# A change to a kernel

A Trainium2 kernel in Tile. Each change is traced through the code before it is run; then its result is given, and at the end why.

## The kernel

This version passes the check below. Parts that the changes do not touch are left out, as marked.

~~~python
from contextlib import ExitStack
import concourse.bass as bass
import concourse.tile as tile
from concourse import mybir
F32 = mybir.dt.float32
F32R = mybir.dt.float32r
BF16 = mybir.dt.bfloat16
I32 = mybir.dt.int32
AF = mybir.ActivationFunctionType
OP = mybir.AluOpType
AX = mybir.AxisListType
ET = mybir.EngineType
ds = bass.ds
PSUM = bass.MemoryType.PSUM
DRAM = bass.MemoryType.DRAM
P = 128
S = 14
D = 256
H = 4
F = 64
ZW = H * (F + 1)
ZR = ZW + H
WX = D + 2 * H + 1
EW = 3 * H // 2 + 1
LN_EPS = 1e-5
BN_EPS = 1e-5
SLOPE = 0.01
NEG = -1000.0
BIG = 1e30
# ... lines 30 to 36 stand in the diff
XTB = 4
FIRST = 384
CH = 512
IN_RANGE = "the value is an id of a node, which the kinds of inputs bound"
def dram_view(ap, offset, dims):
    return bass.AP(tensor=ap.tensor, offset=ap.offset + offset, ap=dims)
def group_starts(nsub):
    return list(range(0, nsub, S)) + [nsub]
def gnn(ctx, tc, io, N, E):
    nc = tc.nc
    NSUB = -(-E // P)
    gs = group_starts(NSUB)
    G = len(gs) - 1
    KT = max(1, sum(t >= NSUB - 24 for t in gs[1:-1]))
    GU = NSUB // S
    GB = min(XB_FROM, G)
    NB = -(-N // P)
    NW = (NB + 1) * P
# ... lines 55 to 59 left out
    const = ctx.enter_context(tc.tile_pool(name="const", bufs=1))
    dram = ctx.enter_context(tc.tile_pool(name="dram", bufs=1, space=DRAM))
# ... lines 62 to 66 left out
    dl_tab = dram.tile([NSUB, P], BF16, name="dl_tab")
    nc.scalar.preload_act_table_set("natural_log_exp_and_others")
    src_sb = const.tile([P, NSUB], I32, name="src_sb")
# ... lines 70 to 79 left out
    ident = consts[:, :P]
# ... lines 81 to 100 left out
    dloc = const.tile([P, NSUB], F32, name="dloc")
    pen_f = const.tile([P, NSUB + 1], F32, name="pen_f")
# ... lines 103 to 108 left out
    def minus_first(out, dst_i, firsts):
        k = firsts.shape[1]
        w = dst_i.shape[1]
# ... lines 112 to 120 left out
    def order(r, pool):
        c0, c1, _ = parts[r]
# ... lines 123 to 133 left out
    w1_sb = const.tile([P, 2, D], F32, name="w1_sb")
    w2_sb = const.tile([P, 2, D], F32, name="w2_sb")
    cols = const.tile([P, 4, 2], F32, name="cols")
    b1_c, b2_c, ga_c, bt_c = (cols[:, i, :] for i in range(4))
# ... lines 138 to 148 left out
    keep0 = const.tile([P, G], F32, name="keep0")
# ... lines 150 to 156 left out
    def load_rest():
        if G > 1:
            nc.sync.dma_start(src_sb[:, n0:], io["src_p"][:, n0:])
        nc.scalar.dma_start(w1_sb, io["W1"].rearrange("(k p) f -> p k f", p=P))
        nc.scalar.dma_start(w2_sb, io["W2"].rearrange("(k p) f -> p k f", p=P))
        nc.scalar.dma_start(cols, io["cols"].rearrange("p (a c) -> p a c", c=2))
        nc.scalar.dma_start(ope, io["eps"].partition_broadcast(P))
    def places_rest():
# ... lines 165 to 174 left out
        nc.vector.memset(keep0, 0.0)
        if G > 1:
            nc.vector.tensor_tensor(keep0[:, :G - 1], last[:, :G - 1], first[:, 1:], op=OP.is_equal)
        nc.vector.tensor_tensor(whole0, last, first, op=OP.is_equal)
        nc.vector.tensor_mul(whole0, whole0, keep0)
        nc.vector.tensor_sub(nbs, last, first)
        nc.vector.tensor_scalar(span_i, nbs[:1], float(P - 1), 0.0, op0=OP.min, op1=OP.max)
        nc.vector.memset(nbs, float(N))
        if G > 1:
            nc.vector.tensor_copy(nbs[:, :G - 1], first[:, 1:])
# ... lines 185 to 191 stand in the diff
        v0 = 2 * len(parts)
        dg = wk.tile([P, G], F32, tag="hw", name="dg")
        if G > 1:
            nc.vector.tensor_sub(dg[:, :G - 1], first[:, 1:], first[:, :G - 1])
            nc.vector.tensor_scalar(dg[:, :G - 1], dg[:, :G - 1], float(P), None, op0=OP.is_gt)
            nc.vector.tensor_reduce(vio[:, v0:v0 + 1], dg[:, :G - 1], axis=AX.X, op=OP.max)
        if G > KT:
            nc.vector.tensor_scalar(vio[:, v0 + 1:v0 + 2], first[:, G - KT - 1:G - KT], float(N - P), None,
                                    op0=OP.is_gt)
        nc.vector.tensor_scalar(vio[:, v0 + 2:v0 + 3], first[:, G - 1:], float(N - P), None, op0=OP.is_lt)
        nc.vector.tensor_scalar(dg[:, :G], nbs, float(P), None, op0=OP.is_gt)
        nc.vector.tensor_reduce(vio[:, v0 + 3:v0 + 4], dg[:, :G], axis=AX.X, op=OP.max)
# ... lines 204 to 214 stand in the diff
                nc.vector.tensor_reduce(wc[:, k, D + a * H:D + (a + 1) * H],
                                        ws.rearrange("p (h f) -> p h f", h=H), axis=AX.X, op=OP.add)
        yield
        ones_m = wk.tile([P, P], F32, tag="mk", name="ones_m")
        nc.vector.memset(ones_m, 1.0 / D)
        nc.vector.memset(wc[:, :, WX - 1:], 1.0 / D)
        pm = psum.tile([P, WX - 1], F32, tag="pt", name="pm")
        for k in range(2):
            nc.tensor.matmul(pm, ones_m, wc[:, k, :WX - 1], start=(k == 0), stop=(k == 1))
        yield
        for k in range(2):
            nc.vector.tensor_sub(wc[:, k, :WX - 1], wc[:, k, :WX - 1], pm)
        pv = psum.tile([1, 1], F32, tag="pt", name="pv")
        nc.tensor.matmul(pv, vsum, ones_m[:, :1], start=True, stop=True)
        yield
        tf = wk.tile([1, 1], F32, tag="vsum", name="tf")
        nc.vector.tensor_scalar(tf, pv, 0.0, None, op0=OP.is_gt)
        nc.vector.tensor_copy(trips, tf)
    def break_columns():
        h = NSUB // 2
        for c0, c1 in ((1, h), (h, NSUB)):
            nc.vector.tensor_tensor(pen_f[:, c0:c1], dloc[:, c0:c1], dloc[:, c0 - 1:c1 - 1], op=OP.not_equal)
            nc.vector.tensor_scalar(pen_f[:, c0:c1], pen_f[:, c0:c1], -BIG, None, op0=OP.mult)
            yield
        nc.vector.memset(pen_f[:, :GU * S].rearrange("p (g s) -> p g s", s=S)[:, :, 0], -BIG)
        for g in range(GU, G):
            nc.vector.memset(pen_f[:, gs[g]:gs[g] + 1], -BIG)
        nc.vector.memset(pen_f[:, NSUB:], -BIG)
    def break_rows(psum, wk):
        gi = wk.tile([P, 2], I32, tag="gi", name="gi", bufs=1)
        nc.vector.memset(gi, -(1 << 20))
        nc.sync.dma_start(gi[:G, :1], io["gfl"][:G].unsqueeze(1))
        if G > 1:
            nc.sync.dma_start(gi[1:G, 1:], io["gfl"][G:2 * G - 1].unsqueeze(1))
        fl = wk.tile([P, 2, G], F32, tag="fl", name="fl", bufs=1)
        whole = dloc[:, :GU * S].rearrange("p (g s) -> p g s", s=S)
        for c, e in ((0, 0), (1, S - 1)):
            nc.vector.tensor_copy(fl[:, c, :GU], whole[:, :, e])
            for g in range(GU, G):
                t = gs[g] if c == 0 else gs[g + 1] - 1
                nc.vector.tensor_copy(fl[:, c, g:g + 1], dloc[:, t:t + 1])
        pr = psum.tile([P, 2, P], F32, tag="pt", name="pr")
        for c in range(2):
            nc.tensor.transpose(pr[:G, c, :], fl[:, c, :], ident)
        yield
        gf2 = wk.tile([P, 2], F32, tag="gf2", name="gf2", bufs=1)
        nc.vector.tensor_copy(gf2, gi)
        fx = wk.tile([P, P + 1], F32, tag="fx", name="fx", bufs=1)
        lx = wk.tile([P, P + 1], F32, tag="lx", name="lx", bufs=1)
        nc.vector.memset(fx[:G, P:], BIG)
        nc.vector.tensor_copy(fx[:G, :P], pr[:G, 0])
        nc.vector.tensor_sub(lx[:G, :1], gf2[:G, 1:], gf2[:G, :1])
        nc.vector.tensor_copy(lx[:G, 1:], pr[:G, 1])
        yield
        pen = wk.tile([P, 3, P + 1], F32, tag="pen", name="pen", bufs=1)
        nc.vector.memset(pen[:G], 0.0)
        nc.vector.tensor_tensor(pen[:G, 0], fx[:G], lx[:G], op=OP.not_equal)
        nc.vector.tensor_tensor(pen[:G, 1, :P], lx[:G, 1:], lx[:G, :P], op=OP.not_equal)
        nc.vector.tensor_tensor(pen[:G, 2, :P], fx[:G, 1:], fx[:G, :P], op=OP.not_equal)
        nc.vector.tensor_scalar(pen[:G], pen[:G], -BIG, None, op0=OP.mult)
        nc.sync.dma_start(pen_tab, pen[:G].rearrange("g a p -> g (a p)"))
    def place_rows(t0, psum, wk):
        w = min(P, NSUB - t0)
        pr = psum.tile([P, P], F32, tag="pt", name="pr2")
        nc.tensor.transpose(pr[:w], dloc[:, t0:t0 + w], ident)
        yield
        yield
        pb = wk.tile([P, P], BF16, tag="pb", name="pb")
        nc.scalar.copy(pb[:w], pr[:w])
        nc.sync.dma_start(dl_tab[t0:t0 + w], pb[:w])
    def rsqrt_steps(out, var, tmp):
        nc.scalar.activation(out, var, AF.Ln, bias=eps_c)
# ... lines 287 to 295 left out
    def weave(*steps):
        todo = list(steps)
        while todo:
            todo = [s_ for s_ in todo if next(s_, True) is None]
    def rsqrt(*args):
        weave(rsqrt_steps(*args))
    def split3(out, v, pool):
        r = pool.tile(list(v.shape), F32, tag="split", name="split_r")
# ... lines 304 to 307 left out
    def rows_of(hw, psum, tag):
        p = psum.tile([P, D], F32, tag=tag, name="rows")
        for k in range(2):
            nc.tensor.transpose(p[:, k * P:(k + 1) * P], hw[:, k], ident)
        return p
    def finish(o, ag, h, rstd, pool):
        for _ in finish_steps(o, ag, h, rstd, pool):
            pass
    def finish_steps(o, ag, h, rstd, pool):
        den = ag[:, :, F]
# ... lines 318 to 322 left out
        nc.vector.tensor_tensor(t.rearrange("p (h f) -> p h f", f=F), ag[:, :, :F],
# ... lines 324 to 332 left out
        next(steps)
# ... lines 334 to 336 left out
        nc.scalar.activation(o, t, AF.Identity, bias=rs[:, 1:], scale=rs[:, :1])
    stage = ExitStack()
    tab = stage.enter_context(tc.tile_pool(name="tab", bufs=1))
    h2T = tab.tile([P, 2, NW], F32, name="h2T")
    eap = stage.enter_context(tc.tile_pool(name="eap", bufs=3))
    cuts = [0] + [min(c0, NB * P) for c0 in range(FIRST, NB * P + CH, CH)]
    if cuts[-1] - cuts[-2] > P:
# ... lines 344 to 376 stand in the diff
            nc.vector.tensor_scalar(mk, iota_r, nbs[:, g:g + 1], None, op0=OP.is_lt)
            pm = pool.tile([P, 2, P], F32, tag="pmk", name="pmk")
            for m in range(2):
                nc.vector.scalar_tensor_tensor(pm[:, m], p2[:, m], 1.0, mk, op0=OP.mult, op1=OP.mult,
                                               accum_out=g_sum[:, m, g:g + 1])
            nc.vector.tensor_scalar(g_mean[:, :, g], g_sum[:, :, g], rnb[:, g:g + 1], None, op0=OP.mult)
            for m in range(2):
                nc.vector.scalar_tensor_tensor(pm[:, m], mk, g_mean[:, m, g:g + 1], pm[:, m],
                                               op0=OP.mult, op1=OP.subtract)
                nc.scalar.activation(pm[:, m], pm[:, m], AF.Square, accum_out=g_sq[:, m, g:g + 1])
        return part
    def edge_messages(early, width, src_cols, ea, pool, gp, pe):
        xg = gp.tile([P, 2, D], F32, tag="xg", name="xg")
# ... lines 390 to 393 left out
        pt = pe.tile([P, 2, D], F32, tag="pe", name="pt")
        if early:
            nc.tensor.matmul(pt[:, :width], ones3, bias3[:, :width], start=True, stop=False)
        for i in range(width):
            nc.tensor.matmul(pt[:, i, :], ea(i), we_sb, start=not early, stop=(not early or i == width - 1))
        tt = pool.tile([P, 2, D], F32, tag="tt", name="tt")
        nc.vector.tensor_add(tt[:, :width], pt[:, :width], xg[:, :width])
        return tt
# ... lines 402 to 404 left out
    def merge(*args):
        for _ in merge_steps(*args):
            pass
    def merge_steps(m, v, s_, m_, q_, n_, total, d):
        w = m_.shape[2]
# ... lines 410 to 421 left out
    def stats_early(pool, wk):
        for k, w in (("es", SE), ("em", SE), ("eq", SE), ("dif", SE)):
# ... lines 424 to 426 left out
        if SG > 0:
# ... lines 428 to 432 left out
            yield from merge_steps(ST["em"][:, :, 0], ST["eq"][:, :, 0], g_sum[:, :, :SG], g_mean[:, :, :SG], g_sq[:, :, :SG],
                  nbs[:, :SG], rn, wk.tile([P, D], F32, tag="dif", name="dif", bufs=1)[:, :2 * SG].rearrange("p (m g) -> p m g", m=2))
            nc.vector.tensor_scalar(ST["es"][:, :, 0], ST["em"][:, :, 0], en[:, :1], None, op0=OP.mult)
        nc.vector.tensor_copy(en[:, SE - G + SG:], nbs[:, SG:])
    def stats_of_groups(mv, mp):
# ... lines 438 to 440 left out
        merge(mean, var, ST["es"], ST["em"], ST["eq"], ST["en"], 1.0 / N, ST["dif"])
        nc.vector.tensor_scalar(var, var, 1.0 / N, 0.0, op0=OP.mult, op1=OP.max)
        nc.vector.tensor_add(mean, mean, b2_c)
    AHEAD = []
    with ExitStack() as st:
        gp = st.enter_context(tc.tile_pool(name="gp", bufs=11))
        ldp = st.enter_context(tc.tile_pool(name="ldp", bufs=1))
# ... lines 448 to 501 stand in the diff
            xw = wk.tile([P, D], F32, tag="xw", name="xw", bufs=3)
            nc.sync.dma_start(xw, io["x"][ds(base, P)])
            return xw
        def first_table():
            b_bc = be_bc.unsqueeze(1).to_broadcast([P, TB, D])
            whole = N // (TB * P) * TB * P
            todo = [(r0, r0 + TB * P, P, TB) for r0 in range(0, whole, TB * P)]
            for r0 in range(whole, N, P):
                todo.append((r0, min(r0 + P, N), min(P, N - r0), 1))
            loaded = []
            for i in range(len(todo) + LEAD):
                if i < len(todo):
                    a0, a1, n, b = todo[i]
                    if wide and i % (LEAD + 1) == 0:
                        xr = pen_f[:, :TB * D].rearrange("p (b d) -> p b d", b=TB)
                    else:
                        xr = gp.tile([P, TB, D], F32, tag="xr", name="xr", bufs=LEAD + (not wide))
                    xr = xr[:n, :b]
                    nc.sync.dma_start(xr, io["x"][a0:a1].rearrange("(p b) d -> p b d", p=n))
                    loaded.append(xr)
                if i >= LEAD:
                    a0, a1, n, b = todo[i - LEAD]
                    xr = loaded.pop(0)
                    nc.vector.tensor_tensor(xr, xr, b_bc[:n, :b], op=OP.add)
                    nc.sync.dma_start(xb_tab[a0:a1].rearrange("(p b) d -> p b d", p=n), xr)
                yield
        def pieces(g):
            t0, t1 = gs[g], gs[g + 1]
            ea_t = eap.tile([P, SP_], F32, tag="ea", name="ea_t")
            cuts = [0, 2, 8, t1 - t0] if g == 0 else [0, t1 - t0]
            for c0, c1 in zip(cuts, cuts[1:]):
                if c1 > c0:
                    nc.sync.dma_start(ea_t[:, c0 * P:c1 * P], io["eaT"][:, (t0 + c0) * P:(t0 + c1) * P])
            for t in range(t0, t1):
                EA[t] = ea_t[:, (t - t0) * P:(t - t0 + 1) * P]
        def ahead():
            c0 = AHEAD[-1][1] if AHEAD else 0
            c1 = max([c for c in cuts if c0 <= c <= c0 + SP_ // 2], default=c0)
            if c1 > c0:
# ... lines 541 to 543 left out
                AHEAD.append((c0, c1, xa))
        def hot(g):
# ... lines 546 to 551 left out
            for i in range(n):
                nc.scalar.activation(oh[:, i], iota_r, AF.Square, bias=dloc[:, gs[g] + i:gs[g] + i + 1], scale=-1.0)
# ... lines 554 to 556 left out
            for c0, c1 in ((0, h), (h, n)):
                if c1 > c0:
                    nc.scalar.activation(oh[:, c0:c1], oh[:, c0:c1].bitcast(F32), AF.Relu, bias=1.0, scale=-2.0)
                yield
        def zeros():
            for c0 in range(0, NW, 640):
                nc.scalar.copy(h2T[:, :, c0:min(c0 + 640, NW)], nil.to_broadcast([P, 2, min(640, NW - c0)]))
                yield
        pairs_ = [(g, j0, min(2, gs[g + 1] - gs[g] - j0)) for g in range(G) for j0 in range(0, gs[g + 1] - gs[g], 2)]
        EA, OH, ACC, XW = {}, {}, {}, {}
        early = stats_early(stat, wk)
        PT, XG, HL = {}, {}, {}
        def fetch(k):
            g, j0, w = pairs_[k]
            XG[k] = gp.tile([P, 2, D], F32, tag="xg", name="xg")
# ... lines 572 to 576 left out
        def features(k):
            g, j0, w = pairs_[k]
            pt = PT[k] = pe.tile([P, 2, D], F32, tag="pe", name="pt")
            if g < GB:
                nc.tensor.matmul(pt[:, :w], ones3, bias3[:, :w], start=True, stop=False)
            for i in range(w):
                nc.tensor.matmul(pt[:, i, :], EA.pop(gs[g] + j0 + i), we_sb, start=not g < GB, stop=(not g < GB or i == w - 1))
        def sums(k):
            g, j0, w = pairs_[k]
            nc.vector.tensor_add(PT[k][:, :w], PT[k][:, :w], XG.pop(k)[:, :w])
# ... lines 587 to 590 left out
        def lower(k):
            g, j0, w = pairs_[k]
            nc.vector.scalar_tensor_tensor(HL[k][:, :w, 1], PT.pop(k)[:, :w], 0.0, HL[k][:, :w, 0].bitcast(F32),
                                           op0=OP.max, op1=OP.subtract)
        def add_up(k):
            g, j0, w = pairs_[k]
            n = gs[g + 1] - gs[g]
            if j0 == 0:
                ACC[g] = pg.tile([P, 2, D], F32, tag="acc", name="acc")
            hl = HL.pop(k)
            for i in range(w):
                nc.tensor.matmul(ACC[g].rearrange("p a d -> p (a d)"), OH[g][:, j0 + i],
                                 hl[:, i].rearrange("p a d -> p (a d)"), start=(j0 + i == 0), stop=(j0 + i == n - 1))
        K = len(pairs_)
        firsts_ = [k for k in range(K) if pairs_[k][1] == 0]
        lasts_ = [k for k in range(K) if k + 1 == K or pairs_[k + 1][1] == 0]
        TG = max(0, min(G - 3, GB + len(parts) + 2))
        with tc.manual_schedule(engines={ET.DVE, ET.PE, ET.Activation, ET.SP}):
            def run(gen):
                for _ in gen:
                    pass
            run(positions(0, ldp))
            pieces(0)
            bias_rows(gp.tile([P, TB * D], F32, tag="xr", name="row", bufs=LEAD + (not wide)))
            run(hot(0))
            load_rest()
            XW[0] = window(0)
            if G > 1:
                pieces(1)
# ... lines 620 to 626 stand in the diff
                features(f)
            def step(queue):
                while queue:
                    if next(queue[0], True) is None:
# ... lines 631 to 651 stand in the diff
                        pieces(g + 2)
                    else:
                        ahead()
                    if g + 1 < G:
                        XW[g + 1] = window(g + 1)
                    if g == GB - 1:
                        while step(rest):
                            pass
                j = k - firsts_[g] if k < K else 99
                if k + LOOK < K:
                    fetch(k + LOOK)
                if k < K:
                    sums(k)
                    upper(k)
                    if 1 <= k:
# ... lines 667 to 679 stand in the diff
                    run(fill)
                elif 2 <= k < 31 and k % 3:
                    next(fill, None)
                if j >= 1 and k >= 3:
# ... lines 684 to 695 stand in the diff
                    step(rest)
                if g >= GB:
                    step(checks)
                if k < K and g == TG and pairs_[k][1] == 0:
                    while step(side):
# ... lines 701 to 717 stand in the diff
    if "h2T" in io:
        nc.sync.dma_start(io["h2T"].rearrange("(k p) n -> p k n", p=P), h2T)
    def middle(h2T, stats, ahead=()):
        with ExitStack() as st:
            mp = st.enter_context(tc.tile_pool(name="mp", bufs=1))
            BB = CH // P
            yp = st.enter_context(tc.tile_pool(name="yp", bufs=2))
            zp = st.enter_context(tc.tile_pool(name="zp", bufs=1))
            sm = st.enter_context(tc.tile_pool(name="sm", bufs=3))
            pz = st.enter_context(tc.tile_pool(name="pz", bufs=4, space=PSUM))
# ... lines 728 to 739 left out
            late = [ci for ci, (c0, c1) in enumerate(cs) if not any(a0 <= c0 and c1 <= a1 for a0, a1, _ in ahead)]
# ... lines 741 to 745 left out
            for ci, (c0, c1) in enumerate(cs):
# ... lines 747 to 749 left out
            def relus(ci, k):
# ... lines 751 to 753 left out
                nc.scalar.activation(M["hn", ci][:, k, :c1 - c0], h2T[:, k, c0:c1], AF.Relu,
                                     bias=sh[:, k:k + 1], scale=sc[:, k:k + 1])
            def add_x(ci):
                c0, c1 = cs[ci]
                hn = M["hn", ci][:, :, :c1 - c0]
                nc.vector.tensor_tensor(hn, hn, M.pop(("xt", ci)), op=OP.add)
# ... lines 760 to 773 left out
            def products(ci):
                c0, c1 = cs[ci]
                hn, sq = M.pop(("hn", ci)), M.pop(("sq", ci))
                qs = M["out", ci] = []
                for b in range((c1 - c0) // P):
                    if b % 2 == 0:
                        qs.append(pz.tile([P, 2, 4 * P], F32, tag="pz", name="q"))
# ... lines 781 to 786 left out
            def tables_out(ci):
                c0, c1 = cs[ci]
                nb = (c1 - c0) // P
                qs = M.pop(("out", ci))
                two = [(q, j, min(2, nb - j)) for j, q in zip(range(0, nb, 2), qs)]
                mm = sm.tile([P, BB, 2], F32, tag="mm", name="mm")
                for q, j, n in two:
# ... lines 794 to 801 left out
                next(steps)
# ... lines 803 to 805 left out
                for q, j, n in two:
# ... lines 807 to 829 left out
            with tc.manual_schedule(engines={ET.DVE, ET.PE, ET.Activation, ET.SP}):
# ... lines 831 to 843 left out
                for i in range(nch + 3):
                    d = iter(tables_out(i - 3)) if 0 <= i - 3 < nch else iter(())
                    at(relus, i, 0)
                    next(d, None)
# ... lines 848 to 854 left out
                    next(d, None)
# ... lines 856 to 858 left out
                    if i in late and todo:
                        load(todo.pop(0))
# ... lines 861 to 864 left out
    rest_.enter_context(tc.manual_schedule(engines={ET.DVE, ET.PE, ET.Activation, ET.SP}))
    middle(h2T, stats_of_groups, AHEAD)
    stage.close()
    with ExitStack() as st:
        one = st.enter_context(tc.tile_pool(name="one2", bufs=1))
        ring = one.tile([P, RING * S, ZR], F32, name="ring")
        ohp = st.enter_context(tc.tile_pool(name="ohp2", bufs=2))
        wk = st.enter_context(tc.tile_pool(name="wk2", bufs=3))
        yp = st.enter_context(tc.tile_pool(name="yp2", bufs=YB))
        ps = st.enter_context(tc.tile_pool(name="ps2", bufs=1, space=PSUM))
        pa = st.enter_context(tc.tile_pool(name="pa2", bufs=2, space=PSUM))
# ... lines 876 to 881 left out
        for i in range(3):
# ... lines 883 to 886 left out
            downs.append(d_)
            ups.append(u_)
        T = {"slot": 0}
# ... lines 890 to 895 left out
        def gather(g):
# ... lines 897 to 900 left out
            for j, t in enumerate(groups(g)):
# ... lines 902 to 905 left out
        def loads(g):
            n = size(g)
            base = nc.values_load(gf_i[:1, g:g + 1], engines=[ET.SP], min_val=0, max_val=N - 1,
                                  skip_runtime_bounds_check_because=IN_RANGE)
# ... lines 910 to 919 left out
        def load_h(g):
            base = nc.values_load(gf_i[:1, g:g + 1], engines=[ET.SP], min_val=0, max_val=N - 1,
                                  skip_runtime_bounds_check_because=IN_RANGE)
            hw = wk.tile([P, 2, P], F32, tag="hw", name="hw2")
# ... lines 924 to 983 left out
        def rows_between(g):
# ... lines 985 to 989 left out
            both = wk.tile([H, 2, P], F32, tag="both", name="both")
# ... lines 991 to 1018 left out
        def weigh(g, j0, w):
            n = size(g)
            if j0 == 0:
                T["acc", g] = pa.tile([P, H, F + 1], F32, tag="acc", name="acc2")
# ... lines 1023 to 1026 left out
            for i in range(w):
                nc.tensor.matmul(T["acc", g].rearrange("p h f -> p (h f)"), T["oh", g][:, j0 + i, :],
                                 y[:, i].rearrange("p h f -> p (h f)"), start=(j0 + i == 0), stop=(j0 + i == n - 1))
        def leave(g):
            acc = T["acc", g]
            px = rows_of(T.pop(("hw", g)), ps, "px")
            if g > 0:
                pcs = wk.tile([1, ZW], F32, tag="pcs", name="pcs")
                nc.scalar.copy(pcs, T.pop(("pc", g - 1)))
            yield
            if g + 1 < G:
                ag = wk.tile([P, H, F + 1], F32, tag="ag2", name="ag2", bufs=2)
                nc.scalar.copy(ag, acc)
            yield
            if g > 0:
                cr = wk.tile([1, H, F + 1], F32, tag="cr", name="cr")
                if g > 1:
                    nc.vector.scalar_tensor_tensor(pcs, T.pop(("cr", g - 1)).rearrange("p h f -> p (h f)"),
                                                   whole0[:1, g - 1:g], pcs, op0=OP.mult, op1=OP.add)
                nc.vector.tensor_tensor(cr, pcs.rearrange("p (h f) -> p h f", f=F + 1),
                                        T.pop(("dm", g)).unsqueeze(2).to_broadcast([1, H, F + 1]), op=OP.mult)
                nc.vector.tensor_add(acc[:1], acc[:1], cr)
                T["cr", g] = cr
            o = wk.tile([P, D], F32, tag="o", name="o")
            steps = finish_steps(o, T.pop(("acc", g)), px, T.pop(("edw", g))[:, EW - 1:], wk)
            next(steps)
            yield
            if g + 1 < G:
                pc = T["pc", g] = ps.tile([1, ZW], F32, tag="pc", name="pc")
                nc.tensor.matmul(pc, ohlast[:, g:g + 1], ag.rearrange("p h f -> p (h f)"), start=True, stop=True)
            next(steps)
            yield
            for _ in steps:
                pass
            if g + KT < G:
                obase = nc.values_load(gout[:1, g:g + 1], engines=[ET.SP], min_val=0, max_val=N - P,
                                       skip_runtime_bounds_check_because="the value is a minimum with the bound")
                nc.sync.dma_start(io["out"][ds(obase, P)], o)
# ... lines 1065 to 1072 left out
        def among(gg):
            return [g for g in gg if 0 <= g < G]
        def summed(i):
            return among([i - 2] if i <= turn else [i - 2, i - 1] if i == turn + 1 else [i - 1])
        def run(gen):
            for _ in gen:
                pass
        def step(queue):
            while queue:
                if next(queue[0], True) is None:
                    return
                queue.pop(0)
        with tc.manual_schedule(engines={ET.DVE, ET.PE, ET.Activation, ET.SP}):
# ... lines 1086 to 1095 left out
            for i in range(G + 2):
                work = summed(i)
                units = [(g, *u) for g in work for u in pairs(g)]
                hots = [onehots(g) for g in summed(i + 1)]
                outs = [leave(g) for g in summed(i - 1) if ("acc", g) in T]
                parts_, spots = iter(()), []
# ... lines 1102 to 1111 left out
                if i + 2 < G:
                    parts_ = dst_parts(i + 2)
                def some(k, parts=True):
                    for _ in range(min(k, len(units))):
                        weigh(*units.pop(0))
                        if parts:
                            next(parts_, None)
                if i == G - 1 and i > turn + 1:
# ... lines 1120 to 1122 left out
                    step(hots)
                    some(2)
                    step(hots)
# ... lines 1126 to 1128 left out
                    step(hots)
                    step(outs)
                    while units or hots:
                        some(1)
                        step(hots)
# ... lines 1134 to 1136 left out
                while out:
# ... lines 1138 to 1149 left out
                step(hots)
                some(1)
                step(outs)
                step(hots)
                some(1)
                step(hots)
# ... lines 1156 to 1159 left out
                step(hots)
                step(outs)
                some(1)
                step(hots)
                some(1)
                while outs:
                    step(outs)
                while units or hots:
                    some(1)
                    step(hots)
                    if len(work) > 1 and not out and len(units) < 4 and ("acc", work[0]) in T:
                        out = [leave(work[0])]
                    step(out)
                for _ in parts_:
                    pass
    rest_.close()
    def blocks(body):
        with ExitStack() as st:
            one = st.enter_context(tc.tile_pool(name="slow", bufs=1))
# ... lines 1179 to 1182 left out
            with tc.For_i(0, NB, 1):
# ... lines 1184 to 1186 left out
                base = nc.values_load(lo_i[:1], engines=[ET.SP, ET.Activation], min_val=0, max_val=N - P,
                                      skip_runtime_bounds_check_because="the value is a minimum with the bound")
                body(lo_f, base)
    def edge_columns(t, lo_f, pool):
        sc_ = pool.tile([P, 1], I32, tag="s_src", name="s_src")
        dc_ = pool.tile([P, 1], I32, tag="s_dst", name="s_dst")
        nc.sync.dma_start(sc_, io["src_p"][:, ds(t, 1)])
        nc.sync.dma_start(dc_, io["dst_p"][:, ds(t, 1)])
# ... lines 1195 to 1200 left out
    def slow_first(h2T, lo_f, base):
        with ExitStack() as st:
            pool = st.enter_context(tc.tile_pool(name="sl0", bufs=1))
            pps = st.enter_context(tc.tile_pool(name="sl0p", bufs=1, space=PSUM))
            tot = pool.tile([P, D], F32, name="tot")
            nc.vector.memset(tot, 0.0)
            with tc.For_i(0, NSUB, 1) as t:
                sc_, oh = edge_columns(t, lo_f, pool)
                ea1 = pool.tile([P, P], F32, name="ea1")
                nc.sync.dma_start(ea1, io["eaT"][:, ds(t * P, P)])
                tt = edge_messages(False, 1, lambda i: sc_, lambda i: ea1, pool, pool, pps)
                nc.vector.tensor_scalar(tt[:, 0], tt[:, 0], 0.0, None, op0=OP.max)
                acc = pps.tile([P, D], F32, name="s_acc")
                nc.tensor.matmul(acc, oh, tt[:, 0], start=True, stop=True)
                nc.vector.tensor_add(tot, tot, acc)
            xw = pool.tile([P, 2, P], F32, name="xw")
            nc.sync.dma_start(xw, io["xT"].rearrange("(k p) n -> p k n", p=P)[:, :, ds(base, P)])
            pT = pps.tile([P, 2, P], F32, tag="pt", name="s_pT")
            for k in range(2):
# ... lines 1220 to 1227 stand in the diff
            pps = st.enter_context(tc.tile_pool(name="sl1p", bufs=1, space=PSUM))
            fp = pool.tile([P, 1], F32, name="s_fp")
            nc.vector.tensor_add(fp, iota_c, lo_f)
            e7w = pool.tile([P, EW], F32, name="s_edw")
            nc.sync.dma_start(e7w, ed_tab[ds(base, P)])
            edw = e7w.bitcast(BF16)[:, :3 * H]
            hw = pool.tile([P, 2, P], F32, name="s_hw2")
            nc.sync.dma_start(hw, hT_tab.rearrange("(k p) n -> p k n", p=P)[:, :, ds(base, P)])
            sel = pool.tile([H, H, P], F32, name="s_sel")
            nc.vector.tensor_copy(sel, ident[:H, :H].unsqueeze(2).to_broadcast([H, H, P]))
# ... lines 1238 to 1242 left out
            def logits(t):
# ... lines 1244 to 1248 left out
                nc.sync.dma_start(dbc, io["dst_row"][ds(t * P, P)].partition_broadcast(P))
                ohT = pool.tile([P, P], BF16, tag="s_ohT", name="s_ohT")
                nc.vector.tensor_scalar(ohT, dbc, fp, None, op0=OP.is_equal)
                pd = pps.tile([P, H, 3], F32, tag="s_pd", name="s_pd")
# ... lines 1253 to 1261 left out
            with tc.For_i(0, NSUB, 1) as t:
                zg, oh, ohT, v = logits(t)
                pv = pps.tile([H, P], F32, tag="s_pv", name="s_pv")
                nc.tensor.transpose(pv, v, ident)
                vT = pool.tile([H, P], F32, name="s_vT")
                nc.scalar.copy(vT, pv)
                pen = pool.tile([P, P], F32, name="s_pen")
                nc.vector.tensor_scalar(pen, ohT, -1.0, BIG, op0=OP.add, op1=OP.mult)
                pb = pps.tile([P, H, P], F32, name="s_pb")
# ... lines 1271 to 1278 left out
            with tc.For_i(0, NSUB, 1) as t:
                zg, oh, ohT, v = logits(t)
                pd = pps.tile([P, H, 3], F32, tag="s_pd", name="s_pdm")
# ... lines 1282 to 1291 left out
                acc = pps.tile([P, ZW], F32, name="s_acc1")
                nc.tensor.matmul(acc, oh, y.rearrange("p h f -> p (h f)"), start=True, stop=True)
                nc.vector.tensor_add(tot, tot, acc.rearrange("p (h f) -> p h f", f=F + 1))
            o = pool.tile([P, D], F32, name="s_o")
            finish(o, tot, rows_of(hw, pps, "s_px"), e7w[:, EW - 1:], pool)
            nc.sync.dma_start(io["out"][ds(base, P)], o)
    def stats_of_all(h2T):
        def stats(mv, mp):
            cuts = [(c, min(c + 512, N)) for c in range(0, N, 512)]
            st6 = mp.tile([P, 2, len(cuts), 6], F32, name="st6")
            for k in range(2):
                for i, (c0, c1) in enumerate(cuts):
                    nc.vector.bn_stats(st6[:, k, i, :], h2T[:, k, c0:c1])
                nc.vector.bn_aggr(mv[:, k, :], st6[:, k].rearrange("p a b -> p (a b)"))
        return stats
    redo = nc.values_load(trips, min_val=0, max_val=1, skip_runtime_bounds_check_because="it is 0 or 1")
    with tc.For_i(0, redo, 1):
        with tc.tile_pool(name="tab_s", bufs=1) as ts_:
            h2s = ts_.tile([P, 2, NW], F32, name="h2s")
            nc.vector.memset(h2s, 0.0)
            blocks(lambda lo_f, base: slow_first(h2s, lo_f, base))
            if "h2T" in io:
                nc.sync.dma_start(io["h2T"].rearrange("(k p) n -> p k n", p=P), h2s)
            middle(h2s, stats_of_all(h2s))
        blocks(slow_second)
def kernel(**inputs):
# ... lines 1318 to 1322 left out
    N, E = x.shape[0], src.shape[0]
    NSUB = -(-E // P)
    starts = group_starts(NSUB)
    EP = NSUB * P
    NW = (-(-N // P) + 1) * P
    def padded(v, n, fill):
        return np.concatenate([v, np.full((n - v.shape[0],), fill, v.dtype)])
    def by_part(v):
        return np.concatenate([v[a * P:b * P].reshape(P, b - a) for a, b in zip(starts, starts[1:])], axis=1)
    def columns(v):
        return v.reshape(2, P).T
    xT = np.zeros((D, NW), x.dtype)
    xT[:, :N] = x.T
    xp = np.zeros((NW, D), x.dtype)
    xp[:N] = x
    eap = np.zeros((EP, P), ea.dtype)
    eap[:E] = ea
    eaT = np.concatenate([eap[a * P:b * P].reshape(P, b - a, P).transpose(2, 1, 0).reshape(P, (b - a) * P)
                          for a, b in zip(starts, starts[1:])], axis=1)
# ... lines 1342 to 1345 left out
    firsts = np.concatenate([np.zeros((1,), dst.dtype), dst[[t * P for t in starts[1:-1]]]])
    lasts = dst[[min(t * P, E) - 1 for t in starts[1:]]]
    arrays = {
# ... lines 1349 to 1360 left out
        "att": a["L1_gnn_att"].reshape(H, 2, F).transpose(1, 0, 2).reshape(2 * H * F),
# ... lines 1362 to 1364 left out
    io = {k[3:]: nc.dram_tensor(k, v.shape, mybir.dt.from_np(v.dtype), kind="ExternalInput").ap()
# ... lines 1366 to 1373 left out
kernel.debug = {}
~~~

## The check

Each version is built for the chip and then run in the instruction-level simulator with its race detector on. The run must end, and the outputs must be finite and agree with the reference within bounds. A version can fail by a data race, a semaphore race, a deadlock, NaN or inf, wrong values, a read of memory that it has not written, or a refusal by the build. The simulator fills memory that was never written with NaN and refuses most reads of bytes that still belong to an earlier tile. Tile gives a tile its slot at its first write; tiles of one tag take their slots in the order in which the code first writes them, while other ready work may be reordered; a deadlock over slots is found when the kernel is built.

## Change 1, to the kernel above

~~~diff
--- before.py
+++ after.py
@@ -30,7 +30,7 @@
 XB_FROM = 8
 TB = 4
 LEAD = 2
-LOOK = 3
+LOOK = 4
 RING = 5
 YB = 8
 SHORT = 7
@@ -185,7 +185,7 @@
         nc.vector.tensor_sub(nbs, nbs, first)
         nc.vector.tensor_scalar(rnb, nbs, 1.0, None, op0=OP.max)
         nc.vector.reciprocal(rnb, rnb)
-    def tables(psum, wk):
+    def tables(psum, wk, scratch):
         nc.vector.memset(negs, -BIG)
         nc.vector.tensor_scalar(gout, gf_i[:1, :G], float(N - P), None, op0=OP.min)
         nc.vector.tensor_copy(oidx, fpart[:, G - KT:])
@@ -204,11 +204,11 @@
         vsum = wk.tile([P, 1], F32, tag="vsum", name="vsum")
         nc.vector.tensor_reduce(vsum, vio, axis=AX.X, op=OP.add)
         nc.sync.dma_start(wc[:, :, :D], io["W_h"].rearrange("(k p) f -> p k f", p=P))
-        att = wk.tile([P, 2, D], F32, tag="tt", name="att", bufs=1)
+        att = scratch("att")
         nc.sync.dma_start(att, io["att"].partition_broadcast(P).rearrange("p (a f) -> p a f", a=2))
         yield
         yield
-        ws = wk.tile([P, D], F32, tag="ag", name="ws")
+        ws = wk.tile([P, D], F32, tag="dif", name="ws", bufs=1)
         for k in range(2):
             for a in range(2):
                 nc.vector.tensor_mul(ws, wc[:, k, :D], att[:, a, :])
@@ -344,33 +344,25 @@
         cuts.insert(-1, cuts[-1] - P)
     cs = list(zip(cuts, cuts[1:]))
     stat = stage.enter_context(tc.tile_pool(name="stat", bufs=1))
-    def mlp(hw, h2_dst, pool, pps, parts_=(None,), room=None):
-        w = len(parts_) * P
-        p1 = pps.tile([P, 2, w], F32, tag="pt", name="p1")
-        r1 = pool.tile([P, 2, w], F32, tag="r1", name="r1", bufs=1)
-        for m in range(2):
-            for k in range(2):
-                nc.tensor.matmul(p1[:, m, :], w1_sb[:, k, m * P:(m + 1) * P], hw[:, k, :w],
-                                 start=(k == 0), stop=(k == 1))
-            yield 1 if m == 0 else 3
+    def product(p, w_, hw, m):
+        for k in range(2):
+            nc.tensor.matmul(p[:, m, :], w_[:, k, m * P:(m + 1) * P], hw[:, k], start=(k == 0), stop=(k == 1))
+    def relu1(r1, p1):
         for m in range(2):
             nc.scalar.activation(r1[:, m, :], p1[:, m, :], AF.Relu, bias=b1_c[:, m:m + 1])
-        if room and not room[1] and len(parts_) > 1:
-            room[0] = 3
-        yield 3
-        p2 = pps.tile([P, 2, w], F32, tag="pt", name="p2")
+    def add_b2(h2, p2):
         for m in range(2):
-            for k in range(2):
-                nc.tensor.matmul(p2[:, m, :], w2_sb[:, k, m * P:(m + 1) * P], r1[:, k, :],
-                                 start=(k == 0), stop=(k == 1))
-            yield 1 if m == 0 else 3
-        for i, part in enumerate(parts_):
-            for m in range(2):
-                nc.scalar.activation(h2_dst(m, i), p2[:, m, i * P:(i + 1) * P], AF.Identity, bias=b2_c[:, m:m + 1])
-        for i, part in enumerate(parts_):
-            if part is not None:
-                yield 1
-                part(p2[:, :, i * P:(i + 1) * P])
+            nc.scalar.activation(h2(m), p2[:, m], AF.Identity, bias=b2_c[:, m:m + 1])
+    def mlp(hw, h2, pool, pps):
+        p1 = pps.tile([P, 2, P], F32, tag="pt", name="p1")
+        r1 = pool.tile([P, 2, P], F32, tag="r1", name="r1", bufs=1)
+        for m in range(2):
+            product(p1, w1_sb, hw, m)
+        relu1(r1, p1)
+        p2 = pps.tile([P, 2, P], F32, tag="pt", name="p2")
+        for m in range(2):
+            product(p2, w2_sb, r1, m)
+        add_b2(h2, p2)
     def part_stats(g, pool):
         def part(p2):
             mk = pool.tile([P, P], F32, tag="mk", name="mk")
@@ -448,54 +440,76 @@
         wk = st.enter_context(tc.tile_pool(name="wk", bufs=2))
         hlp = st.enter_context(tc.tile_pool(name="hlp", bufs=6))
         ohp = st.enter_context(tc.tile_pool(name="ohp", bufs=3))
-        pe = st.enter_context(tc.tile_pool(name="pe", bufs=4, space=PSUM))
-        pg = st.enter_context(tc.tile_pool(name="pg", bufs=3, space=PSUM))
+        pe = st.enter_context(tc.tile_pool(name="pe", bufs=5, space=PSUM))
+        pg = st.enter_context(tc.tile_pool(name="pg", bufs=2, space=PSUM))
         pps = st.enter_context(tc.tile_pool(name="pps", bufs=1, space=PSUM))
         carried = [None]
         wide = pen_f.shape[1] >= TB * D
-        def totals(g, acc, xw, hw):
-            ag = wk.tile([P, D], F32, tag="ag", name="ag")
+        AG = {}
+        taken = [False]
+        def totals(g, acc, xw):
+            ag = AG[g] = wk.tile([P, D], F32, tag="ag", name="ag", bufs=3)
             nc.vector.scalar_tensor_tensor(ag, xw, opem[:, g:g + 1], acc[:, 1], op0=OP.mult, op1=OP.add)
             nc.vector.tensor_add(ag, ag, acc[:, 0])
-            yield 3
-            pT = acc[:, 0].rearrange("p (k n) -> p k n", k=2)
-            for k in range(2):
-                nc.tensor.transpose(pT[:, k, :], ag[:, k * P:(k + 1) * P], ident)
-            yield 4
-            nc.scalar.copy(hw, pT)
-            yield 1
+        def carry(g, hw):
             old = carried[0]
-            if old is not None:
-                nc.vector.tensor_add(hw[:, :, 0], hw[:, :, 0], old)
             if g + 1 < G:
                 end = nc.values_load(span_i[:1, g:g + 1], engines=[ET.DVE], min_val=0, max_val=P - 1,
                                      skip_runtime_bounds_check_because="the value is clamped")
-                new = wk.tile([P, 2], F32, tag="carry", name="carry")
-                nc.vector.tensor_scalar(new, pT[:, :, ds(end, 1)].rearrange("p k o -> p (k o)"), keep0[:, g:g + 1],
+                new = carried[0] = wk.tile([P, 2], F32, tag="carry", name="carry")
+                nc.vector.tensor_scalar(new, hw[:, :, ds(end, 1)].rearrange("p k o -> p (k o)"), keep0[:, g:g + 1],
                                         None, op0=OP.mult)
                 if old is not None:
                     nc.vector.scalar_tensor_tensor(new, old, whole0[:, g:g + 1], new, op0=OP.mult, op1=OP.add)
-                carried[0] = new
-        HW = {}
-        room = [0, False]
-        def flush(g, acc, xw):
-            two = G - G % 2 - 2
-            if g < two and g % 2 == 0:
-                HW[g + 1] = wk.tile([P, 2, 2 * P], F32, tag="hw", name="hw")
-                yield from totals(g, acc, xw, HW[g + 1][:, :, :P])
-                return
-            hw = HW.pop(g, None)
-            if hw is None:
-                hw = wk.tile([P, 2, P], F32, tag="hw", name="hw1")
-                yield from totals(g, acc, xw, hw)
-                both = [g]
-            else:
-                yield from totals(g, acc, xw, hw[:, :, P:])
-                both = [g - 1, g]
-            yield -3
+            if old is not None:
+                nc.vector.tensor_add(hw[:, :, 0], hw[:, :, 0], old)
+        def flush(gg):
+            n = len(gg)
+            taken[0] = True
+            pT = pps.tile([P, n, 2, P], F32, tag="pt", name="pT")
+            for i, g in enumerate(gg):
+                ag = AG.pop(g)
+                for k in range(2):
+                    nc.tensor.transpose(pT[:, i, k, :], ag[:, k * P:(k + 1) * P], ident)
+            yield 3, False
+            hw = wk.tile([P, 2, n * P], F32, tag="hw", name="hw")
+            nc.scalar.copy(hw.rearrange("p k (i c) -> p i k c", i=n), pT)
+            taken[0] = False
+            yield 1, False
+            for i, g in enumerate(gg):
+                carry(g, hw[:, :, i * P:(i + 1) * P])
+            yield 6, True
+            taken[0] = True
+            p1 = pps.tile([P, 2, n * P], F32, tag="pt", name="p1")
+            product(p1, w1_sb, hw, 0)
+            yield 1, False
+            product(p1, w1_sb, hw, 1)
+            yield 2, False
+            r1 = wk.tile([P, 2, n * P], F32, tag="r1", name="r1", bufs=1)
+            relu1(r1, p1)
+            taken[0] = False
             bases = [nc.values_load(gf_i[:1, q:q + 1], engines=[ET.Activation], min_val=0, max_val=N - 1,
-                                    skip_runtime_bounds_check_because=IN_RANGE) for q in both]
-            yield from mlp(hw, lambda m, i: h2T[:, m, ds(bases[i], P)], wk, pps, [part_stats(q, wk) for q in both], room)
+                                    skip_runtime_bounds_check_because=IN_RANGE) for q in gg]
+            yield 5, True
+            taken[0] = True
+            p2 = pps.tile([P, 2, n * P], F32, tag="pt", name="p2")
+            product(p2, w2_sb, r1, 0)
+            yield 1, False
+            product(p2, w2_sb, r1, 1)
+            yield 3, False
+            of = [p2[:, :, i * P:(i + 1) * P] for i in range(n)]
+            for b, p_ in zip(bases, of):
+                add_b2(lambda m: h2T[:, m, ds(b, P)], p_)
+            yield 1, False
+            for g, p_ in zip(gg, of):
+                part_stats(g, wk)(p_)
+            taken[0] = False
+        class Spare:
+            def tile(self, shape, dtype, tag, name):
+                t = pe.tile([P, 2, D], F32, tag="pe", name=name).rearrange("p a d -> p (a d)")
+                if len(shape) == 2:
+                    return t[:shape[0], :shape[1]]
+                return t[:shape[0], :shape[1] * shape[2]].rearrange("p (a b) -> p a b", a=shape[1])
         def window(g):
             base = nc.values_load(gf_i[:1, g:g + 1], engines=[ET.SP], min_val=0,
                                   max_val=N - 1, skip_runtime_bounds_check_because=IN_RANGE)
@@ -620,7 +634,7 @@
             side = [positions(r, ldp) for r in range(1, len(parts))]
             rest = [first_table()]
             checks = [order(r, ldp) for r in range(len(parts))]
-            hots, active, extras = iter(()), [], []
+            hots, active, extras, due, pair, made = iter(()), [], [], [], [], LOOK - 1
             fill = zeros()
             for f in range(min(LOOK, K)):
                 fetch(f)
@@ -631,21 +645,25 @@
                         return True
                     queue.pop(0)
                 return False
-            def drive(k, hurry):
+            def drive(k, g):
+                def gap(n):
+                    return k + (1 if g >= G - 3 else (n + 1) // 2 if g >= G - 6 else n)
+                while due and k >= due[0][0] and len(AG) < 3:
+                    _, q, acc, xw = due.pop(0)
+                    totals(q, acc, xw)
+                    pair.append(q)
+                    if q % 2 or q == G - 1:
+                        active.append([gap(3), flush(list(pair)), True])
+                        pair.clear()
                 for a in list(active):
-                    if k >= a[0] and (a[2] > 0 or active[0] is a):
-                        a[2] = next(a[1], 0)
-                        if hurry and a[2] > 0 and k < K:
-                            a[2] = next(a[1], 0)
-                        if a[2] == 0:
+                    if k >= a[0] and not (a[2] and taken[0]):
+                        n = next(a[1], None)
+                        if n is None:
                             active.remove(a)
                         else:
-                            a[0] = k + (1 if hurry else abs(a[2]))
-                            if a[2] < 0:
-                                a[2] = -1
+                            a[0], a[2] = gap(n[0]), n[1]
             for k in range(K + 2):
                 g = pairs_[min(k, K - 1)][0]
-                hurry = room[1] = g >= G - 3
                 if k < K and pairs_[k][1] == 0:
                     hots = hot(g + 1) if g + 1 < G else iter(())
                     if g + 2 < G:
@@ -667,13 +685,14 @@
                         lower(k - 1)
                 elif k == K:
                     lower(k - 1)
-                if k + LOOK < K:
-                    features(k + LOOK)
+                while made < min(k + LOOK - bool(extras), K - 1):
+                    made += 1
+                    features(made)
                 if k >= 2:
                     add_up(k - 2)
                     if k - 2 in lasts_:
                         gg = pairs_[k - 2][0]
-                        active.append([k + (1 if hurry else 4), flush(gg, ACC.pop(gg), XW.pop(gg)), 1])
+                        due.append((k + (1 if g >= G - 3 else 4), gg, ACC.pop(gg), XW.pop(gg)))
                 if k == min(2, K - 1):
                     places_rest()
                 if k == (31 if G > 8 else 1):
@@ -684,12 +703,9 @@
                     next(hots, None)
                 if k < K and pairs_[min(k + 1, K - 1)][0] != g:
                     run(hots)
-                drive(k, hurry)
-                if room[0]:
-                    room[0] -= 1
-                    if extras and next(extras[0], True) is not None:
-                        extras.pop(0)
-                        room[0] = 0
+                drive(k, g)
+                if extras and next(extras[0], True) is not None:
+                    extras.pop(0)
                 if len(side) >= len(parts) - 1 or not rest:
                     step(side)
                 if 2 <= k < K and k % 2 == 0:
@@ -701,17 +717,16 @@
                         pass
                     while step(checks):
                         pass
-                    extras = [tables(pps, wk), break_columns(), break_rows(pps, wk)]
-                    extras += [place_rows(t0, pps, wk) for t0 in range(0, NSUB, P)]
-                    room[0] = 0
+                    extras = [tables(Spare(), wk, lambda name: gp.tile([P, TB, D], F32, tag="xr", name=name, bufs=LEAD + (not wide))[:, :2]), break_columns(), break_rows(Spare(), wk)]
+                    extras += [place_rows(t0, Spare(), wk) for t0 in range(0, NSUB, P)]
                 if k == K - 1:
                     ahead()
                 if k >= K - 19:
                     next(early, None)
             run(early)
-            while active:
+            while due or active:
                 k += 1
-                drive(k, True)
+                drive(k, G)
             for q in (side, rest, checks, extras):
                 while step(q):
                     pass
@@ -1220,8 +1235,7 @@
                 nc.tensor.transpose(pT[:, k, :], tot[:, k * P:(k + 1) * P], ident)
             hw = pool.tile([P, 2, P], F32, name="s_hw")
             nc.vector.scalar_tensor_tensor(hw, xw, ope, pT, op0=OP.mult, op1=OP.add)
-            for _ in mlp(hw, lambda m, i: h2T[:, m, ds(base, P)], pool, pps):
-                pass
+            mlp(hw, lambda m: h2T[:, m, ds(base, P)], pool, pps)
     def slow_second(lo_f, base):
         with ExitStack() as st:
             pool = st.enter_context(tc.tile_pool(name="sl1", bufs=1))
~~~

### Trace

1. Hunks in order.
 - `LOOK` goes 3→4. This moves `fetch`, `features` and the count of live `pe` tiles.
 - `tables` takes `scratch`. `att` moves to gp tag `xr`; `ws` moves from wk tag `ag` to tag `dif`, bufs=1.
 - `mlp` splits into `product`, `relu1` and `add_b2`, and becomes a plain function.
 - PSUM: `pe` 4→5, `pg` 3→2, `pps` 1.
 - `totals`, `carry` and `flush` are rewritten. Transposes go to a `pps` tile, `ag` gets bufs=3, and `taken` guards the bank.
 - `Spare` gives `tables`, `break_rows` and `place_rows` a `pe` tile.
 - `drive` uses `due`, `pair` and `gap`. `features` runs under `made`. `extras` run every step.
 - `slow_first` calls `mlp` directly.

2. PSUM space and shapes. 5+2+1 = 8 banks. `pT` [P,2,2,P] is 512 fp32, 2 KiB, one bank; `p1` and `p2` [P,2,256] are the same. In `product`, m=0 completes both k before m=1 starts. The Trainium skill's PSUM page says a starting matmul clears bits, not data, over the bank, so the finished m=0 half is safe. The copy into `hw.rearrange("p k (i c) -> p i k c", i=n)` has shape [P,n,2,P], equal to `pT`.

3. Does `carry` keep the arithmetic? Before, `new` read `pT`, which never held `old`. Now `new` reads `hw[:, :, ds(end, 1)]` ahead of `nc.vector.tensor_add(hw[:, :, 0], hw[:, :, 0], old)`, so even end=0 reads the bare sum. `carried[0]` is replaced after `old` is saved. Each old carry has its last read before the tile two later is written, so two slots serve.

4. `pe` slots with five buffers.
 - Without extras at step k, `lower(k-1)` precedes `features(k+4)`. Tiles k..k+4 live, five.
 - With extras the limit is k+3, so four plus one Spare. At the switch k0, `made` is k0+4; at k0+1 `lower(k0)` frees one and no feature is added, before the first Spare is taken.
 - Is more than one Spare ever live? `pm` is last read by `tensor_sub` before `pv` is written. `pr` in `break_rows` is read wholly in the next segment, and each `place_rows` ends before the next begins. One at a time.

5. `pg` with two. `ACC[g+2]` is first written at first[g+1]+9, while `totals(g)` is emitted at first[g+1]+5. `AG` holds at most two waiting groups when the next even one arrives seven steps later, so `len(AG) < 3` does not stall it, and three `ag` slots suffice. `xw` has three slots: g, g+1 and g+2 overlap, and g-1 is gone.

6. The single `pps` bank in the steady state. Count from the step that adds the odd group's last pair: totals +4, `pT` +7, copy +10, carry +11, `p1` +17, `relu1` +20, `p2` +25, part_stats +30. Pairs repeat every 14 steps. Modulo 14 the bank is held 7–10, 3–6 and 11–2: disjoint. `r1` (bufs=1) lives +20 to +26 and the next is written at +34. `hw` lives +10 to +18, the next from +24.

7. Can a later flush write `r1` while an earlier one still needs it? `relu1` sets `taken[0] = False` and yields `5, True`; another flush may then take the bank for its `p1`, reach its own `relu1`, and wait for an `r1` whose reader is not yet issued. That would be a cycle, since the earlier `p2` needs the bank held by the later `p1`. So the compressed ends need running.

8. Even G, f = first[G-2].
 - Pair (G-8,G-7): `pT` f-21, `p1` due f-15. The pair before it, blocked one step by this `pT`, starts `p2` at f-18 and ends at f-14, so `p1` starts at f-14, `relu1` f-12, `p2` f-9, end f-5.
 - (G-6,G-5): due f-7, starts f-5, `p1` f-2, `relu1` f, `p2` f+1, end f+4.
 - (G-4,G-3): due f+3, starts f+4, `p1` f+7, `relu1` f+9, `p2` f+10, end f+13.
 - (G-2,G-1), last group of L pairs: starts at f+10+L or later, its `p1` at least three steps on.

 No `p1` falls between another's `relu1` and `p2`.

9. Odd G, f = first[G-1]; the last flush holds one group.
 - A=(G-3,G-2): `pT` f+3, `p1` f+6, `relu1` f+8. B starts at f+L+3.
 - L=3 to 5: B takes `pT` at f+8 (for L=3 and 4 after waiting), copies at f+9, and A takes `p2` at f+10. Closed.
 - L=6, 7: A already holds `p2`. Closed.
 - L=1: B's `pT` is f+4, its carry f+6; at f+8 A frees the bank and, in the same pass over `active`, B starts `p1`. At f+10 B's `relu1` writes `r1` while A's `p2` products are unissued: the cycle of step 7.
 - L=2: the same, with A's `relu1` at f+9.

 So odd G with a last group of at most four subtiles would deadlock. The test's sizes stand in no printed line. The `wide` branch suggests NSUB of 1023 or more may be meant, but fixes no parity.

10. `ws` under `dif`. All its writes and reads lie in one segment of `tables`. The other user, `stats_early`, runs from K-19. With many groups TG is GB plus a few, far ahead, so it finishes first. With few groups the two could interleave; the yields of `merge_steps` are left out.

11. `att` on `xr`. `rest` is drained at the start of group GB-1, before TG when G is large; `[:, :2]` is [P,2,D]. `ones_m` (tag `mk`) lives from T+4 to T+5, which is 7·TG+5, i.e. 5 or 12 modulo 14; part_stats falls at 3 modulo 14. No clash over two slots. `dg` under `hw` is used at once.

12. Are group statistics ready for `stats_early`? SG is left out. The old flush took about 28 steps after the last pair; the new one 30, but halved from group G-6. For G=90, L=2, groups 80 and 81 finish at 602, before K-19=606, and 82 and 83 at 611, not later than before. No new lateness shows for such a size.

13. Lookahead: four pairs against seven in a group, so `EA` and `xb_tab` are prepared as the `pieces(g + 2)` and `rest` lines require. In `slow_first`, `p1`, `r1` and `p2` are used strictly in sequence. Wk space: `ag` +1 KiB, `att` −2 KiB where `tt` has no other wk user.

14. Weighing. The riskiest access is `r1` with one slot beside the handover of the single `pps` bank; the spacing of 14 and the even-G ends close it. Odd G with a very short last group leaves a build deadlock, which rests on an unseen size. Everything else traced closes, so a pass is forecast, with deadlock as the main alternative.

Verdict before the run: it passes the check (chance of passing: 66 in 100).

### Result

The version passed the check.

## Why change 1 passed

A near version deadlocked:

~~~text
DeadlockException: Deadlock detected!
Tile att_4384 (needed by I-4385, InstDMACopy from kernel.py::208) is waiting for a slot of tag 'r1' of pool 'wk' (bufs=1); all of that tag's slots are held by r1_4339.
Tile xg_4651 (needed by I-4654, InstDMACopy from kernel.py::588) is waiting for a slot of tag 'xg' (without tag= or offset=, a tile's tag is its name) of pool 'gp' (bufs=11); all of that tag's slots are held by xg_4323, xg_4348, xg_4386, xg_4406, xg_4434, xg_4461, xg_4504, xg_4533, xg_4551, xg_4573, xg_4600.
If the tiles on a line above must be live at the same time, raise bufs= for their tag or give some of them another tag.
[cut]
~~~

From that version to this one:

~~~diff
--- before.py
+++ after.py
@@ -186,5 +186,5 @@
         nc.vector.tensor_scalar(rnb, nbs, 1.0, None, op0=OP.max)
         nc.vector.reciprocal(rnb, rnb)
-    def tables(psum, wk):
+    def tables(psum, wk, scratch):
         nc.vector.memset(negs, -BIG)
         nc.vector.tensor_scalar(gout, gf_i[:1, :G], float(N - P), None, op0=OP.min)
@@ -205,5 +205,5 @@
         nc.vector.tensor_reduce(vsum, vio, axis=AX.X, op=OP.add)
         nc.sync.dma_start(wc[:, :, :D], io["W_h"].rearrange("(k p) f -> p k f", p=P))
-        att = wk.tile([P, 2, D], F32, tag="r1", name="att", bufs=1)
+        att = scratch("att")
         nc.sync.dma_start(att, io["att"].partition_broadcast(P).rearrange("p (a f) -> p a f", a=2))
         yield
@@ -718,5 +718,5 @@
                     while step(checks):
                         pass
-                    extras = [tables(Spare(), wk), break_columns(), break_rows(Spare(), wk)]
+                    extras = [tables(Spare(), wk, lambda name: gp.tile([P, TB, D], F32, tag="xr", name=name, bufs=LEAD + (not wide))[:, :2]), break_columns(), break_rows(Spare(), wk)]
                     extras += [place_rows(t0, Spare(), wk) for t0 in range(0, NSUB, P)]
                 if k == K - 1:
~~~

The place most easily broken is the slot that `att` takes inside the edge loop. `att = scratch("att")` puts it on gp's `xr`, whose other printed users are the bias row before the loop and `first_table`. For large G, `if g == GB - 1:` drains `rest` before the TG block creates `tables`. All earlier `xr` readers and stores are then already issued, so the slot frees without any later instruction.

The near version asked for wk's `r1`, one slot. Its message says `att_4384` waits on it while `r1_4339` holds it. `r1` stays held from `relu1` until the second `product(p2, w2_sb, r1, 1)`, which follows `yield 5, True` and further steps of the loop. The likely cycle: the vector multiplies that read `att` stand ahead of later `sums` and `lower`; PE's `add_up` needs those and stands ahead of the `p2` products; the products must release `r1`. The `xg` line, eleven tiles held, fits `sums` no longer consuming gathers; the rest is cut.

The rule, from the message and the code: a single-slot tile must not be awaited ahead of the instruction that frees it, where that instruction needs, or stands in an engine's fixed order behind, work that needs the awaited tile. Before change 1, `att` used tag `tt`, not `r1`.

On a chip. No chip run of this version is shown, and a pass in the simulator leaves that open.

The trace in hindsight. The forecast was right, and its account of `r1` was near the real hazard. Step 11 decided it: `att` moves to `xr`, after `rest` is drained. The drain is why no later instruction is needed to free that slot; step 11 does not say so, and in the near version the slot did need one. The modulo-14 bank spans, the `ones_m` steps and the end-of-run tables recount as written. The pass settles that the tested size avoids the short odd tail of step 9; that tail, one or two pairs in the last group, is not run, and its cycle does follow from the code. Steps 10 and 12 rested on left-out lines (yields of `merge_steps`, SG), and the size in step 12 was chosen.

To carry over. When a scratch tile borrows another tag in a hand-ordered loop, check whether every holder's last reader is issued before the borrower's consumers. A one-slot tag held across yields can close a cycle through the engine queues.
